# A change to a kernel

A Trainium2 kernel in raw Bass. Each change is traced through the code before it is run; then its result is given, and at the end why.

## The inputs

From the reference program:

~~~python
kernel_name = 'mk_gps_d1_gnn_r8_bff6d9'
~~~

The reference program's inputs, by name, type and shape:

~~~text
x: float32 [384, 1024]
src: int32 [12288]
dst: int32 [12288]
edge_type_5: int32 [12288]
L0_gnn_edge_type_weights: float32 [4]
L0_gnn_wq: float32 [1024, 1024]
L0_gnn_bq: float32 [1024]
L0_gnn_wk: float32 [1024, 1024]
L0_gnn_bk: float32 [1024]
L0_gnn_wv: float32 [1024, 1024]
L0_gnn_bv: float32 [1024]
L0_gnn_wiq: float32 [1024, 1024]
L0_gnn_biq: float32 [1024]
L0_gnn_wik: float32 [1024, 1024]
L0_gnn_bik: float32 [1024]
L0_gnn_wiv: float32 [1024, 1024]
L0_gnn_biv: float32 [1024]
L0_gnn_wo: float32 [1024, 1024]
L0_gnn_bo: float32 [1024]
L0_mix_Wq: float32 [1024, 1024]
L0_mix_bq: float32 [1024]
L0_mix_Wk: float32 [1024, 1024]
L0_mix_bk: float32 [1024]
L0_mix_Wv: float32 [1024, 1024]
L0_mix_bv: float32 [1024]
L0_mix_Wo: float32 [1024, 1024]
L0_mix_bo: float32 [1024]
L0_ffn_base_W: float32 [1024, 1024]
L0_ffn_base_b: float32 [1024]
L0_ffn_disc_mu: float32 [8, 1024]
L0_ffn_disc_sigma: float32 [8, 1024]
L0_ffn_down_W: float32 [8, 1024, 64]
L0_ffn_down_b: float32 [8, 64]
L0_ffn_up_W: float32 [8, 64, 1024]
L0_ffn_up_b: float32 [8, 1024]
L0_ffn_conv_W: float32 [8, 1024, 1024]
L0_ffn_conv_b: float32 [8, 1024]
~~~

## The kernel

This version passes the check below. Parts that the changes do not touch are left out, as marked.

~~~python
from contextlib import ExitStack
import concourse.bass as bass
from concourse import mybir
F32 = mybir.dt.float32
F32R = mybir.dt.float32r
I32 = mybir.dt.int32
U32 = mybir.dt.uint32
ALU = mybir.AluOpType
ACT = mybir.ActivationFunctionType
X = mybir.AxisListType.X
ds = bass.ds
P = 128
N = 384
D = 1024
NT = N // P
KB = D // P
HD = 64
HALF = 512
E = 12288
CH = E // P
CJ = 3
STEPS = CH // CJ
STREAMS = 4
DEEP = CH // STREAMS
QUARTERS = (1, 2, 3, 0)
DEAD = 262144.0
EXPERTS = 8
R = 64
EPS = 1e-5
SCALE = 1.0 / HD ** 0.5
ABSENT = -1e30
SLOTS = 3
WARM = 21
FILL = 4
FIRST = 32
QUAD = 32
NQ = P // QUAD
JOBS = 40
SPARE = 4
A_SLOTS = (0, 1, 2, SLOTS + SPARE - 1)
A_USES = [(A_SLOTS[a % 4], a // 4) for a in range(FIRST)]
A_BANKS = (0, 1, 6, 7)
DEPTH = len(A_SLOTS) - 1
def slot_use(r):
    return r % SLOTS, FIRST // 4 + r // SLOTS
V2_JOBS = ((0, 1, 2, 3), (5, 6, 7, 8))
K2_FIRST = 4
def pair_jobs(j):
    first = 9 + 4 * j
    if j == KB - 1:
        return None, first + 1, first, first + 2
    return first, first + 1, first + 2, first + 3
TAIL = [slot_use(JOBS + b) for b in range(23)]
SPARE_FIRST = (0, 0, 0, FIRST // 4)
C_USES = TAIL[:16]
E_USES = [(SLOTS + n, SPARE_FIRST[n]) for n in range(SPARE)] + TAIL[16:20]
V_USES = [(SLOTS + n, SPARE_FIRST[n] + 1) for n in range(SPARE)] + TAIL[20:23] + [(SLOTS, 2)]
BIAS_ROW = 96
def score_bank(h, t):
    return 1 if h and t == NT - 1 else 2 + 3 * h + t
V2_BANKS = ((2, 3, 4), (5, 6, 7))
C_BANKS = ((3, 4, 6), (0, 5, 2))
E_BANKS = ((3, 2, 6), (0, 4, 5))
V_BANKS = (1, 7)
LN_BANKS = ((6, 4, 2), (6, 4, 0))
C_ID, C_TRI, C_ONES, C_EIDX, C_ONE, C_ALL = 0, 128, 256, 384, 392, 520
def gps_layer(nc, x, out, weights, conv, down, upT, up_b, down_b, conv_b, disc, bias_cols,
              rows, edge_weights, edge_rows, edge_cols, consts):
    with ExitStack() as ctx:
        def sb(name, shape, dt):
            return ctx.enter_context(nc.sbuf_tensor(name, shape, dt))
        def sem(name):
            return ctx.enter_context(nc.semaphore(name))
        key_dram = nc.dram_tensor("key_dram", [CH, P], F32, kind="Internal").ap()
        turn_dram = [nc.dram_tensor(f"turn{h}", [P, NT * N], F32, kind="Internal").ap() for h in range(2)]
        tables = [nc.dram_tensor(f"table{g}", [N * N, 1], F32, kind="Internal").ap() for g in range(STREAMS)]
# ... lines 77 to 86 left out
        U = sb("U", [P, 6 * D], F32)
        x_rows = U[:, 0:NT * D].rearrange("p (t d) -> p t d", t=NT)
# ... lines 89 to 105 left out
        cst = sb("cst", [P, C_ALL], F32)
# ... lines 107 to 133 left out
        PS = ctx.enter_context(nc.psum_tensor("PS", [P, 8, HALF], F32))
        raw += [V2[:].rearrange("p k n -> p (k n)")[:, n * D:(n + 1) * D] for n in range(3)]
        raw += [mask[:].rearrange("p t n -> p (t n)")[:, 0:D]]
        for part, k_tile, p_tile in ((w_hi, T1[0], probT[0]), (w_lo, T1[1], probT[1])):
# ... lines 138 to 140 left out
        k2f = U[:, NT * D:2 * NT * D]
        blank = Q2[:, 0:NT, :]
        bare = U[:, 4608:4608 + NT * P].rearrange("p (t n) -> p t n", t=NT)
        bias_rows = k2f[BIAS_ROW:BIAS_ROW + 2, 0:D]
        raw_down = k2f[:, D:D + KB * R].rearrange("p (k r) -> p k r", k=KB)
        raw_up = k2f[:, D + 512:D + 512 + KB * R].rearrange("p (k r) -> p k r", k=KB)
        raw_upb = k2f[:, 2 * D:2 * D + KB]
        raw_downb = k2f[:, 2 * D + 8:2 * D + 9]
        h_low = k2f[:, 2 * D + 16:2 * D + 16 + N]
        h_sum = k2f[:, 2 * D + 400:2 * D + 400 + N]
# ... lines 151 to 153 left out
        t0h = T0[0][:].rearrange("p k n -> p (k n)")
        t0l = T0[1][:].rearrange("p k n -> p (k n)")
        wd = t0h[:, 0:KB * P].rearrange("p (k m) -> p k m", k=KB)
        hT = [t0h[:, D:D + N], t0h[:, D + N:D + 2 * N]]
        aug = [t0l[:, c * D:(c + 1) * D].rearrange("p (k m) -> p k m", k=KB) for c in range(2)]
        pc = [T2[c][:].rearrange("p k n -> p (k n)")[:, 0:D] for c in range(2)]
        disc_in = sb("disc_in", [P, 2, EXPERTS, KB], F32)
# ... lines 161 to 251 left out
        small_in = sem("small_in")
        convb_in = sem("convb_in")
        down_hi = sem("down_hi")
        down_ready = sem("down_ready")
        aug_hi = sem("aug_hi")
        aug_ready = sem("aug_ready")
        aug_zero = sem("aug_zero")
        hdown_done = sem("hdown_done")
        hlow_ready = sem("hlow_ready")
        h_step = sem("h_step")
        hT_hi = sem("hT_hi")
        hT_ready = sem("hT_ready")
        pc_hi = sem("pc_hi")
        base_in = sem("base_in")
        pc_zero = sem("pc_zero")
        bias_hi = sem("bias_hi")
        bias_ready = sem("bias_ready")
        pc_ready = sem("pc_ready")
        y_done = sem("y_done")
        y_ready = sem("y_ready")
        stored = sem("stored")
        block = ctx.enter_context(nc.Block())
        @block.sync
        def _(sp):
            def load_weights(slot, use, src):
                sp.wait_ge(lo_ready[slot], use + 1)
                sp.dma_start(raw[slot][:], src).then_inc(w_in[slot], 16)
            for t in range(NT):
                sp.dma_start(x_rows[:, t, 0:HALF], x[t * P:(t + 1) * P, 0:HALF]).then_inc(x_in[t][0], 16)
            sp.wait_ge(x_in[1][0], 16)
            load_weights(*A_USES[0], weights[0])
            sp.wait_ge(x_in[2][0], 16)
            load_weights(*A_USES[1], weights[1])
            sp.dma_start(cst[:, C_TRI:C_ALL], consts[:, C_TRI:C_ALL]).then_inc(cst_in, 16)
            sp.dma_start(erow_i, edge_rows).then_inc(edges_in, 16)
            sp.dma_start(ecol_i, edge_cols).then_inc(edges_in, 16)
# ... lines 288 to 304 left out
            def blocks_out(j, h):
                sp.wait_ge(block_ready, j * 6 + 3 * h + 3)
                if j:
                    sp.wait_ge(turned_in[h], 64 * j)
                sp.dma_start(turn_dram[h], blocks).then_inc(block_out, 16)
            def turned_back(j, h):
                sp.wait_ge(block_out, 16 * (2 * j + h + 1))
                if h and j:
                    sp.wait_ge(pT_ready, 2 * j)
                for c in range(NQ):
                    sp.dma_start(landing[h][c * QUAD:(c + 1) * QUAD, :].rearrange("j (a y) -> j a y", a=NQ),
                                 turn_dram[h].rearrange("(a j) (c y) -> c j a y", a=NQ, c=NQ)[c]
                                 ).then_inc(turned_in[h], 16)
# ... lines 318 to 337 left out
            for e in range(4, 8):
                load_weights(*E_USES[e], weights[72 + 16 + e])
            sp.wait_ge(x2_turned, NT)
            sp.dma_start(bias_rows[0:1, :], rows[2:3, :]).then_inc(base_in, 16)
            sp.wait_ge(idx_ready, 1)
            expert = sp.value_load(pick_i[0:1, 0:1], min_val=0, max_val=EXPERTS - 1)
            sp.dma_start(raw_down, down[ds(expert, 1)].rearrange("a p k r -> (a p) k r")).then_inc(small_in, 16)
            sp.dma_start(raw_up, upT[ds(expert, 1)].rearrange("a p k r -> (a p) k r")).then_inc(small_in, 16)
            sp.dma_start(raw_upb, up_b[ds(expert, 1)].rearrange("a p k -> (a p) k")).then_inc(small_in, 16)
            sp.dma_start(raw_downb[0:R, :], down_b[ds(expert, 1)].rearrange("a r o -> (a r) o")).then_inc(small_in, 16)
            sp.dma_start(bias_rows[1:2, :], conv_b[ds(expert, 1)]).then_inc(convb_in, 16)
            for b, (s, use) in enumerate(V_USES):
                load_weights(s, use, conv[ds(expert * 8 + b, 1)].rearrange("a p n -> (a p) n"))
            for half in range(2):
                c = slice(half * HALF, (half + 1) * HALF)
                for t in range(NT):
                    sp.wait_ge(y_ready, half * NT + t + 1)
                    sp.dma_start(out[t * P:(t + 1) * P, c], x_rows[:, t, c]).then_inc(stored, 16)
            sp.wait_ge(stored, 16 * 2 * NT)
        @block.gpsimd
        def _(pool):
            def split_lo(slot, use):
                pool.wait_ge(hi_ready[slot], use + 1)
                pool.tensor_tensor(w_lo[slot][:], raw[slot][:], w_hi[slot][:].bitcast(F32),
                                   ALU.subtract).then_inc(lo_ready[slot], 1)
            pool.dma_start(ew[:], edge_weights.partition_broadcast(P)).then_inc(ew_in, 16)
            given = [(lo_ready[s], 1) for s in range(SLOTS + SPARE)] + [
                (w_used[s], 1) for s in range(SLOTS + SPARE)] + [
# ... lines 366 to 377 left out
            for k in range(CH):
# ... lines 379 to 381 left out
                pool.indirect_dma_start(
                    tables[g], bass.IndirectOffsetOnAxis(ap=where[:, k:k + 1], axis=0),
                    evalue[:, k:k + 1], None, bounds_check=N * N - 1,
                    oob_is_err=False).then_inc(scattered[g], 16)
            for g, into in enumerate([mask[:]] + later):
                pool.wait_ge(scattered[g], 16 * (DEEP + 1))
# ... lines 388 to 391 left out
            def mix_lo(j):
                pool.wait_ge(mh_ready, j + 1)
                pool.tensor_tensor(T2[1][:, j, :], mix_v, T2[0][:, j, :].bitcast(F32),
                                   ALU.subtract).then_inc(ml_ready, 1)
            def out_lo(j):
                pool.wait_ge(oh_ready, j + 1)
                high, low = (T0[c][:, j, :].rearrange("p (t a i) -> p a t i", t=NT, a=NQ) for c in range(2))
                pool.tensor_tensor(low, attn_o.rearrange("p (a t i) -> p a t i", t=NT, a=NQ), high.bitcast(F32),
                                   ALU.subtract).then_inc(ol_ready, 1)
            def values(j):
                mine = v2_rows[:, :, j * P:(j + 1) * P].rearrange("p t (h d) -> p t h d", h=2)
                pool.wait_ge(v_copied, 2 * NT)
                if j:
                    pool.wait_ge(pv_done, 2 * j)
                pool.tensor_copy(vs[:, :, :, 0:HD], mine).then_inc(vh_ready, 1)
                pool.wait_ge(vh_ready, j + 1)
                pool.tensor_tensor(vs[:, :, :, HD:P], mine, vs[:, :, :, 0:HD].bitcast(F32),
                                   ALU.subtract).then_inc(vs_ready, 1)
            for j in range(KB):
                if j:
# ... lines 412 to 419 left out
                if j == KB - 1:
                    pool.wait_ge(ql_ready, KB)
                    pool.dma_start(row_bo, rows[0:2, :].partition_broadcast(P)).then_inc(rows_in, 16)
            mix_lo(KB - 1)
            pool.wait_ge(ml_ready, KB)
            pool.wait_ge(pT_ready, KB * 2 - 1)
            pool.wait_ge(block_ready, KB * 6)
            pool.wait_ge(feat_ready, KB)
            pool.dma_start(x_rows, x.rearrange("(t p) d -> p t d", p=P)).then_inc(xr_in, 16)
            out_lo(KB - 1)
            pool.wait_ge(ol_ready, KB)
            pool.wait_ge(w_used[C_USES[15][0]], C_USES[15][1] + 2)
            pool.memset(t0l[:, 0:2 * D].bitcast(F32), 0.0).then_inc(aug_zero, 1)
            pool.wait_ge(aug_zero, 1)
            pool.memset(hT[0][R:P, :].bitcast(F32), 0.0).then_inc(aug_zero, 1)
            pool.wait_ge(aug_zero, 2)
            pool.memset(hT[1][R:P, :].bitcast(F32), 0.0).then_inc(aug_zero, 1)
            pool.wait_ge(aug_zero, 3)
            pool.memset(hT[0][R:R + 1, :].bitcast(F32), 1.0).then_inc(aug_zero, 1)
            pool.wait_ge(aug_zero, 4)
            pool.memset(hT[0][BIAS_ROW:BIAS_ROW + 2, :].bitcast(F32), 1.0).then_inc(aug_zero, 1)
            pool.wait_ge(aug_zero, 5)
            for part in range(2):
                pool.memset(pc[part][BIAS_ROW:P, :].bitcast(F32), 0.0).then_inc(pc_zero, 1)
                pool.wait_ge(pc_zero, part + 1)
            split_lo(*E_USES[7])
        @block.scalar
        def _(act):
            def split_hi(slot, use):
                act.wait_ge(w_in[slot], use * 16 + 16)
                act.wait_ge(w_used[slot], use + 1)
                act.activation(w_hi[slot][:], raw[slot][:], ACT.Copy).then_inc(hi_ready[slot], 1)
            def guess_rstd(n):
                t = n % NT
                act.wait_ge(var_ready, t + 3)
                act.activation(rstd[:, 1, t:t + 1], rstd[:, 0, t:t + 1], ACT.Sqrt).then_inc(rstd_guess, 1)
            def norm_rows(which, done):
                guess_rstd(NT * which)
                guess_rstd(NT * which + 1)
                act.wait_ge(rstd_ready, 2)
                act.activation(xn_rows[:, 1, :], x_rows[:, 1, :], ACT.Identity, scale=rstd[:, 2, 1:2],
                               bias=rstd[:, 3, 1:2]).then_inc(done, 1)
                guess_rstd(NT * which + 2)
            def turned(t, which=0):
                b = LN_BANKS[which][t]
                return PS[:, b:b + 2, :].rearrange("p b (k n) -> p (b k) n", k=4), slice(t * P, (t + 1) * P)
            for t in range(NT):
                act.dma_start(x_rows[:, t, HALF:D], x[t * P:(t + 1) * P, HALF:D]).then_inc(x_in[t][1], 16)
            act.dma_start(cst[:, 0:C_TRI], consts[:, 0:C_TRI]).then_inc(id_in, 16)
            act.wait_ge(warm_ready, 1)
            act.activation(tiny[:, 24:25], w_lo[2][:, 0:1].bitcast(F32), ACT.Sqrt)
# ... lines 471 to 477 left out
            for t in range(NT):
                act.wait_ge(xt_turned, t + 1)
                banks, r = turned(t)
                ks = slice(0, 4 if t == 2 else KB)
                act.activation(xT[0][:, ks, r], banks[:, ks, :], ACT.Copy).then_inc(xt_hi, 1)
                if t == 0:
                    split_hi(*A_USES[0])
# ... lines 485 to 492 left out
            for a in range(FIRST):
# ... lines 494 to 504 left out
                if a == KB:
                    act.wait_ge(cst_in, 16)
                    act.activation(head_ones[:], cst[:, C_ONES:C_ONES + P], ACT.Copy).then_inc(aprep, 1)
            def v2_out(half):
                slot, use = slot_use(V2_JOBS[half][3])
                for t in range(NT):
                    if half and t < NT - 1:
                        act.wait_ge(v_tile, t + 1)
                    else:
                        act.wait_ge(w_used[slot], use + 2)
                    act.activation(v2_rows[:, t, half * HALF:(half + 1) * HALF], PS[:, V2_BANKS[half][t], :],
                                   ACT.Copy).then_inc(v_copied, 1)
            def k2_hi(j, r):
                slot, use = slot_use(r)
                act.wait_ge(w_used[slot], use + 2)
                act.activation(k_part[0], PS[:, 0, 0:N], ACT.Identity,
                               bias=bias[:, 4 * KB + j:4 * KB + j + 1]).then_inc(kh_ready, 1)
            def q2_hi(j):
                if j:
                    act.wait_ge(score_done, 6 * j)
                act.activation(q_part[0][:], Q2[:, j, :], ACT.Copy).then_inc(qh_ready, 1)
# ... lines 526 to 537 left out
            def turned_hi(j, h):
                act.wait_ge(turned_in[h], 64 * (j + 1))
                act.wait_ge(pv_done, 2 * j + h)
                act.activation(probT[0][:].rearrange("p m (a x) -> p a m x", a=NQ),
                               landing[h].rearrange("p (a m x) -> p a m x", a=NQ, m=NT),
                               ACT.Copy).then_inc(pT_hi, 1)
# ... lines 544 to 547 left out
                def exps(h):
                    act.wait_ge(nmax_ready, j * 2 + (h + 1))
                    for t in range(NT):
                        act.activation(prob[:, h, t, :], prob[:, h, t, :], ACT.Exp, bias=nmax[:, h, t:t + 1],
                                       scale=SCALE, accum_out=ssum[:, h, t:t + 1]).then_inc(exp_done, 1)
                def normalise(h):
                    act.wait_ge(recip_done, j * 2 + (h + 1))
                    for t in range(NT):
                        act.activation(prob[:, h, t, :], prob[:, h, t, :], ACT.Copy,
                                       scale=rsum[:, h, t:t + 1]).then_inc(prob_ready, 1)
                def square(dst, bank, n, r):
                    slot, use = slot_use(r)
                    act.wait_ge(w_used[slot], use + 2)
                    act.activation(dst, PS[:, bank, 0:N], ACT.Square,
                                   bias=bias[:, n * KB + j:n * KB + j + 1]).then_inc(sq_done, 1)
# ... lines 563 to 595 left out
            def mix_value(j, rv):
                slot, use = slot_use(rv)
                act.wait_ge(w_used[slot], use + 2)
                if j:
                    act.wait_ge(ml_ready, j)
                act.activation(mix_v, PS[:, 1, 0:N], ACT.Identity,
                               bias=bias[:, 8 * KB + j:8 * KB + j + 1]).then_inc(mixv_ready, 1)
            def pv_copy(j, h):
                act.wait_ge(pv_done, j * 2 + (h + 1))
                if j and h == 0:
                    act.wait_ge(ol_ready, j)
                rows_in_psum = slice(64 * (1 - h), 64 * (1 - h) + 64)
                act.activation(attn_o[64 * h:64 * h + 64, :], PS[rows_in_psum, 7, 0:N],
                               ACT.Copy).then_inc(pv_copied, 1)
            def mix_hi(j):
                act.wait_ge(mix_ready, j + 2)
                act.activation(T2[0][:, j, :], mix_v, ACT.Copy).then_inc(mh_ready, 1)
            def out_hi(j):
                act.wait_ge(o_summed, j * 2 + 3)
                act.activation(T0[0][:, j, :].rearrange("p (t a i) -> p a t i", t=NT, a=NQ),
                               attn_o.rearrange("p (a t i) -> p a t i", t=NT, a=NQ), ACT.Copy).then_inc(oh_ready, 1)
            for j in range(KB):
                pair(j)
# ... lines 619 to 626 left out
            def x2_high(t):
                act.wait_ge(x2_turned, t + 1)
                banks, r = turned(t, 1)
                act.activation(xT[0][:, :, r], banks, ACT.Copy).then_inc(x2_hi, 1)
            def x2_copy(t):
                act.wait_ge(x2_done, t + 1)
                banks, r = turned(t, 1)
                act.activation(xn_T[:, :, r], banks, ACT.Copy).then_inc(x2_copied, 1)
            act.wait_ge(pv_done, 2 * KB)
            for b in range(5, 16):
# ... lines 637 to 659 left out
                act.activation(sq_junk_act, xn_T[:, k, :], ACT.Square,
                               accum_out=moments[:, 1, k:k + 1]).then_inc(moment_sq, 1)
            split_hi(*E_USES[7])
            for b in range(5):
                split_hi(*V_USES[b])
            act.wait_ge(hdown_done, 1)
            act.activation(h_low[0:R, :], PS[R:2 * R, 7, 0:N], ACT.Copy).then_inc(hlow_ready, 1)
            split_hi(*V_USES[5])
            act.wait_ge(h_step, 2)
            act.activation(hT[0][0:R, :], h_sum[0:R, :], ACT.Copy).then_inc(hT_hi, 1)
            split_hi(*V_USES[6])
            split_hi(*V_USES[7])
            for half in range(2):
                slot, use = V_USES[4 * half + 3]
                act.wait_ge(w_used[slot], use + 2)
                act.activation(pc[0][0:BIAS_ROW, half * HALF:(half + 1) * HALF], PS[0:BIAS_ROW, V_BANKS[half], :],
                               ACT.Copy).then_inc(pc_hi, 1)
        @block.vector
        def _(dve):
            normed = [0]
            def step(ins):
                normed[0] += 1
                ins.then_inc(norm_step, 1)
                dve.wait_ge(norm_step, normed[0])
            def half_stats(t, c):
                dve.bn_stats(stats[:, t, c, :], x_rows[:, t, c * HALF:(c + 1) * HALF]).then_inc(norm_step, 1)
                normed[0] += 1
            def row_stats(t):
                dve.wait_ge(norm_step, normed[0])
                step(dve.bn_aggr(mv[:, t, :], stats[:, t, :, :].rearrange("p c s -> p (c s)")))
                dve.tensor_scalar(rstd[:, 0, t:t + 1], mv[:, t, 1:2], EPS, None, ALU.add).then_inc(var_ready, 1)
            def row_norm(which, t, done):
                v, y, z, m = (rstd[:, c, t:t + 1] for c in range(4))
                dve.wait_ge(rstd_guess, t + 3)
# ... lines 694 to 700 left out
                if which or t != 1:
                    dve.tensor_scalar(xn_rows[:, t, :], x_rows[:, t, :], mv[:, t, 0:1], z,
                                      ALU.subtract, ALU.mult).then_inc(done, 1)
            def turned(t, which=0):
                b = LN_BANKS[which][t]
                return PS[:, b:b + 2, :].rearrange("p b (k n) -> p (b k) n", k=4), slice(t * P, (t + 1) * P)
            dve.memset(w_lo[2][:, 0:P + HALF].bitcast(F32), 0.0).then_inc(warm_ready, 1)
            def first_stats(t):
                for c in range(2):
                    dve.wait_ge(x_in[t][c], 16)
                    half_stats(t, c)
            def first_var(ts):
                dve.wait_ge(norm_step, normed[0])
                for t in ts:
                    dve.bn_aggr(mv[:, t, :], stats[:, t, :, :].rearrange("p c s -> p (c s)")).then_inc(norm_step, 1)
                normed[0] += len(ts)
                dve.wait_ge(norm_step, normed[0])
                c = slice(ts[0], ts[-1] + 1)
                dve.tensor_scalar(rstd[:, 0, c], mv[:, c, 1], EPS, None, ALU.add).then_inc(var_ready, 1)
            def first_roots(ts, guess):
                c = slice(ts[0], ts[-1] + 1)
                v, y, z = (rstd[:, n, c] for n in range(3))
                dve.wait_ge(rstd_guess, guess)
                step(dve.reciprocal(y, y))
                step(dve.tensor_tensor(z, y, v, ALU.mult))
                step(dve.scalar_tensor_tensor(out=z, in0=z, scalar=-0.5, in1=y, op0=ALU.mult, op1=ALU.mult))
                step(dve.scalar_tensor_tensor(out=z, in0=z, scalar=1.5, in1=y, op0=ALU.add, op1=ALU.mult))
# ... lines 728 to 736 left out
            for t in (1, 2):
                dve.tensor_scalar(xn_rows[:, t, :], x_rows[:, t, :], mv[:, t, 0:1], rstd[:, 2, t:t + 1],
                                  ALU.subtract, ALU.mult).then_inc(xn_ready, 1)
            def split_weights(slot, use):
                dve.wait_ge(hi_ready[slot], use + 1)
                dve.tensor_tensor(w_lo[slot][:], raw[slot][:], w_hi[slot][:].bitcast(F32),
                                  ALU.subtract).then_inc(lo_ready[slot], 1)
# ... lines 744 to 810 left out
            def default_diagonal():
                dve.wait_ge(first_mask_in, 16)
                dve.wait_ge(id_in, 16)
                for t in range(NT):
                    dve.scalar_tensor_tensor(out=bare[:, t, :], in0=mask[:, t, t * P:(t + 1) * P], scalar=ABSENT,
                                             in1=ident, op0=ALU.is_equal, op1=ALU.mult).then_inc(diag_step, 1)
                dve.wait_ge(diag_step, NT)
                for t in range(NT):
                    dve.copy_predicated(mask[:, t, t * P:(t + 1) * P], bare[:, t, :].bitcast(U32),
                                        ew[:, 3:4].broadcast_to([P, P])).then_inc(diag_step, 1)
                dve.wait_ge(diag_step, 2 * NT)
            def merge_table(g):
                dve.wait_ge(table_in[g], 16)
                dve.tensor_scalar(present, later[g], ABSENT, None, ALU.not_equal).then_inc(mask_step, 1)
                dve.wait_ge(mask_step, 2 * g + 1)
                dve.copy_predicated(mask[:].rearrange("p t n -> p (t n)"),
                                    present.bitcast(U32).rearrange("p t n -> p (t n)"),
                                    later[g].rearrange("p t n -> p (t n)")).then_inc(mask_step, 1)
                dve.wait_ge(mask_step, 2 * g + 2)
# ... lines 830 to 842 left out
            def k2_lo(j):
                dve.wait_ge(kh_ready, j + 1)
                dve.scalar_tensor_tensor(out=k_part[1], in0=PS[:, 0, 0:N],
                                         scalar=bias[:, 4 * KB + j:4 * KB + j + 1], in1=k_part[0].bitcast(F32),
                                         op0=ALU.add, op1=ALU.subtract).then_inc(kl_ready, 1)
            def q2_lo(j):
                dve.wait_ge(qh_ready, j + 1)
                dve.tensor_tensor(q_part[1][:], Q2[:, j, :], q_part[0][:].bitcast(F32),
                                  ALU.subtract).then_inc(ql_ready, 1)
# ... lines 852 to 862 left out
            def pv_sum(j, h):
                r = slice(64 * h, 64 * h + 64)
                dve.wait_ge(pv_copied, j * 2 + (h + 1))
                dve.scalar_tensor_tensor(out=attn_o[r, :], in0=PS[r, 7, 0:N],
                                         scalar=bias[r, 5 * KB + j:5 * KB + j + 1], in1=attn_o[r, :],
                                         op0=ALU.add, op1=ALU.add).then_inc(o_summed, 1)
            def turned_lo(j, h):
                dve.wait_ge(pT_hi, 2 * j + h + 1)
                dve.tensor_tensor(probT[1][:].rearrange("p m (a x) -> p a m x", a=NQ),
                                  landing[h].rearrange("p (a m x) -> p a m x", a=NQ, m=NT),
                                  probT[0][:].rearrange("p m (a x) -> p a m x", a=NQ).bitcast(F32),
                                  ALU.subtract).then_inc(pT_ready, 1)
# ... lines 875 to 890 left out
                def reciprocals(h):
                    dve.wait_ge(exp_done, j * 6 + (3 * h + 3))
                    dve.reciprocal(rsum[:, h, :], ssum[:, h, :]).then_inc(recip_done, 1)
                def turn_blocks(h):
                    dve.wait_ge(block_out, 16 * (2 * j + h))
                    for t in range(NT):
                        dve.wait_ge(prob_ready, j * 6 + 3 * h + t + 1)
                        dve.transpose(blocks.rearrange("p (c m t i) -> p t m c i", c=NQ, m=NT, t=NT)[:, t],
                                      prob[:, h, t, :].rearrange("p (m c i) -> p m c i", m=NT, c=NQ)
                                      ).then_inc(block_ready, 1)
# ... lines 901 to 937 left out
            def add_rows(r):
                if r:
                    dve.wait_ge(res_ready, r * NT)
                for t in range(NT):
                    dve.tensor_tensor(x_rows[:, t, :], x_rows[:, t, :], row_bo[:, r, :], ALU.add).then_inc(res_ready, 1)
            def add_sums(half, t):
                c = slice(half * HALF, (half + 1) * HALF)
                if half and t < NT - 1:
                    dve.wait_ge(c_done, t + 1)
                else:
                    slot, use = C_USES[8 * half + 7]
                    dve.wait_ge(w_used[slot], use + 2)
                dve.tensor_tensor(x_rows[:, t, c], PS[:, C_BANKS[half][t], :], x_rows[:, t, c],
                                  ALU.add).then_inc(x2_ready, 1)
            def x2_low(t):
                dve.wait_ge(x2_hi, t + 1)
                banks, r = turned(t, 1)
                dve.tensor_tensor(xT[1][:, :, r], banks, xT[0][:, :, r].bitcast(F32),
                                  ALU.subtract).then_inc(x2_done, 1)
            for b in range(5, 16):
                split_weights(*C_USES[b])
# ... lines 959 to 985 left out
            dve.wait_ge(x2_copied, NT)
            dve.tensor_reduce(moments[:, 0, :], xn_T, X, ALU.add).then_inc(moment_done, 1)
            for k in range(3):
                if k:
# ... lines 990 to 993 left out
            def lstep(ins):
                ls[0] += 1
                ins.then_inc(loss_step, 1)
                dve.wait_ge(loss_step, ls[0])
# ... lines 998 to 1014 left out
            lstep(dve.tensor_scalar(loss[:, 4, 0:1], loss[:, 4, 0:1], float(EXPERTS - 1), None, ALU.min))
            dve.tensor_copy(pick_i[:], loss[:, 4, 0:1]).then_inc(idx_ready, 1)
            dve.wait_ge(small_in, 64)
            dve.wait_ge(aug_zero, 5)
            dve.tensor_copy(wd[:, :, 0:R], raw_down).then_inc(down_hi, 1)
            dve.tensor_copy(aug[0][:, :, 0:R], raw_up).then_inc(aug_hi, 1)
            dve.tensor_copy(aug[0][:, :, R:R + 1], raw_upb.unsqueeze(2)).then_inc(aug_hi, 1)
            dve.wait_ge(down_hi, 1)
            dve.tensor_tensor(wd[:, :, R:P], raw_down, wd[:, :, 0:R].bitcast(F32), ALU.subtract).then_inc(down_ready, 1)
            dve.wait_ge(aug_hi, 2)
            dve.tensor_tensor(aug[1][:, :, 0:R], raw_up, aug[0][:, :, 0:R].bitcast(F32), ALU.subtract).then_inc(aug_ready, 1)
            dve.tensor_tensor(aug[1][:, :, R:R + 1], raw_upb.unsqueeze(2), aug[0][:, :, R:R + 1].bitcast(F32),
                              ALU.subtract).then_inc(aug_ready, 1)
            def split_p(half):
                c = slice(half * HALF, (half + 1) * HALF)
                dve.wait_ge(pc_hi, half + 1)
                dve.tensor_tensor(pc[1][0:BIAS_ROW, c], PS[0:BIAS_ROW, V_BANKS[half], :],
                                  pc[0][0:BIAS_ROW, c].bitcast(F32), ALU.subtract).then_inc(pc_ready, 1)
            split_weights(*V_USES[0])
            dve.wait_ge(convb_in, 16)
            dve.wait_ge(base_in, 16)
            dve.wait_ge(pc_zero, 2)
            dve.tensor_copy(pc[0][BIAS_ROW:BIAS_ROW + 2, :], bias_rows).then_inc(bias_hi, 1)
            dve.wait_ge(bias_hi, 1)
            dve.tensor_tensor(pc[1][BIAS_ROW:BIAS_ROW + 2, :], bias_rows,
                              pc[0][BIAS_ROW:BIAS_ROW + 2, :].bitcast(F32), ALU.subtract).then_inc(bias_ready, 1)
            for b in (1, 2, 3):
                split_weights(*V_USES[b])
            dve.wait_ge(hlow_ready, 1)
            dve.tensor_tensor(h_sum[0:R, :], PS[0:R, 7, 0:N], h_low[0:R, :], ALU.add).then_inc(h_step, 1)
            dve.wait_ge(h_step, 1)
            dve.tensor_scalar(h_sum[0:R, :], h_sum[0:R, :], raw_downb[0:R, :], 0.0, ALU.add, ALU.max).then_inc(h_step, 1)
            split_weights(*V_USES[4])
            split_weights(*V_USES[5])
            dve.wait_ge(hT_hi, 1)
            dve.tensor_tensor(hT[1][0:R, :], h_sum[0:R, :], hT[0][0:R, :].bitcast(F32), ALU.subtract).then_inc(hT_ready, 1)
            split_weights(*V_USES[6])
            split_weights(*V_USES[7])
            split_p(0)
            split_p(1)
            def final_rows(half):
                c = slice(half * HALF, (half + 1) * HALF)
                for t in range(NT):
                    dve.wait_ge(y_done, half * NT + t + 1)
                    dve.tensor_tensor(x_rows[:, t, c], PS[:, E_BANKS[half][t], :], x_rows[:, t, c],
                                      ALU.add).then_inc(y_ready, 1)
            final_rows(0)
            final_rows(1)
        @block.tensor
        def _(pe):
            def turn(t, turned, which=0, halves=False):
                for k in range(KB):
                    last = pe.transpose(PS[:, LN_BANKS[which][t] + k // 4, (k % 4) * P:(k % 4 + 1) * P],
                                        xn_rows[:, t, k * P:(k + 1) * P], ident)
                    if halves and k == 3:
                        last.then_inc(turned, 1)
                last.then_inc(turned, 1)
            def column_job(slot, use, src, bank):
                o = PS[:, bank, 0:N]
                pe.wait_ge(hi_ready[slot], use + 1)
                for part in range(2):
                    for k in range(KB):
                        pe.matmul(o, w_hi[slot][:, k * P:(k + 1) * P], src[part][:, k, :],
                                  start=(k == 0 and part == 0), stop=False)
                pe.wait_ge(lo_ready[slot], use + 2)
                for k in range(KB):
                    wl = w_lo[slot][:, k * P:(k + 1) * P]
                    last = pe.matmul(o, wl, src[0][:, k, :], start=False, stop=(k == KB - 1))
                last.then_inc(w_used[slot], 1)
            def rows_of(bank, src, weights_in, part, slot, kp, k2, t, start, stop):
                return pe.matmul(bank, src[part][:, 2 * kp + k2, t * P:(t + 1) * P],
                                 weights_in[slot][:, k2 * HALF:(k2 + 1) * HALF], start=start, stop=stop)
            def row_block(slot, use, src, banks, kp, first, final=False):
                pe.wait_ge(hi_ready[slot], use + 1)
                for part in range(2):
                    for k2 in range(2):
                        for t in range(NT):
                            rows_of(banks[t], src, w_hi, part, slot, kp, k2, t,
                                    first and part == 0 and k2 == 0, False)
                pe.wait_ge(lo_ready[slot], use + 2)
                for k2 in range(2):
                    for t in range(NT):
                        last = rows_of(banks[t], src, w_lo, 0, slot, kp, k2, t, False, final and k2 == 1)
                last.then_inc(w_used[slot], 1)
# ... lines 1099 to 1126 left out
            def first_part(r, ks):
                for k in ks:
                    pe.matmul(PS[:, A_BANKS[0], r], w_hi[A_SLOTS[0]][:, k * P:(k + 1) * P],
                              xT[0][:, k, r], start=(r.start == 0 and k == 0), stop=False)
            def whole_part(a, wide, part, start, stop):
                for k in range(KB):
                    last = pe.matmul(PS[:, A_BANKS[a], 0:N], wide[A_SLOTS[a]][:, k * P:(k + 1) * P],
                                     xT[part][:, k, :], start=(start and k == 0), stop=(stop and k == KB - 1))
                return last
# ... lines 1136 to 1186 left out
            def pv(j, h):
                pe.wait_ge(pT_ready, j * 2 + (h + 1))
                pe.wait_ge(vs_ready, j + 1)
                pe.wait_ge(o_summed, j * 2 + (h + 1))
                for m in range(NT):
                    for part in range(2):
                        last = pe.matmul(PS[:, 7, 0:N], vs[:, m, h, :], probT[part][:, m, :],
                                         start=(m == 0 and part == 0), stop=(m == NT - 1 and part == 1))
                last.then_inc(pv_done, 1)
            def coefficients(j):
                pe.wait_ge(feat_hi, j + 1)
                pe.matmul(PS[:, 0, 0:N], head_ones[:], feat[0], start=True, stop=False)
                pe.wait_ge(feat_ready, j + 1)
                pe.matmul(PS[:, 0, 0:N], head_ones[:], feat[1], start=False, stop=True).then_inc(coeff_done, 1)
            pe.wait_ge(aprep, 3)
            for j in range(KB):
# ... lines 1203 to 1258 left out
            for b in range(4):
                row_block(*E_USES[4 + b], xT, [PS[:, n, :] for n in E_BANKS[1]], b, b == 0)
                if b == 0:
                    pe.wait_ge(cst_in, 16)
                    pe.wait_ge(loss_step, 7)
                    pe.matmul(PS[:, 7, 0:EXPERTS], ones_f32, loss[:, 0, :], start=True, stop=True).then_inc(loss_sum, 1)
            def y_sums(half):
                c = slice(half * HALF, (half + 1) * HALF)
                pe.wait_ge(pc_ready, half + 1)
                for t in range(NT):
                    r = slice(t * P, (t + 1) * P)
                    o = PS[:, E_BANKS[half][t], :]
                    pe.matmul(o, hT[0][:, r], pc[0][:, c], start=False, stop=False)
                    pe.matmul(o, hT[1][:, r], pc[0][:, c], start=False, stop=False)
                    pe.matmul(o, hT[0][:, r], pc[1][:, c], start=False, stop=True).then_inc(y_done, 1)
            def x_down():
                pe.wait_ge(down_ready, 1)
                for k in range(KB):
                    for part in range(2):
                        last = pe.matmul(PS[:, 7, 0:N], wd[:, k, :], xT[part][:, k, :],
                                         start=(k == 0 and part == 0), stop=(k == KB - 1 and part == 1))
                last.then_inc(hdown_done, 1)
            x_down()
            pe.wait_ge(aug_ready, 2)
            for b, (s, use) in enumerate(V_USES):
                half, kp = b // 4, b % 4
                o = PS[:, V_BANKS[half], :]
# ... lines 1286 to 1295 left out
                                     start=False, stop=(kp == 3 and k2 == 1))
                last.then_inc(w_used[s], 1)
            pe.wait_ge(hT_ready, 1)
            pe.wait_ge(bias_ready, 1)
            y_sums(0)
            y_sums(1)
def columns(w):
    return w.reshape(KB, P, KB, P).transpose(2, 1, 0, 3).reshape(KB, P, D)
def halves(w):
    return w.reshape(4, 2, P, 2, HALF).transpose(3, 0, 2, 1, 4).reshape(8, P, D)
def kernel(**inputs):
# ... lines 1307 to 1326 left out
    consts = np.zeros((P, C_ALL), np.float32)
    consts[:, C_ID:C_ID + P] = np.eye(P)
    consts[:, C_TRI:C_TRI + P] = lane[None, :] > lane[:, None]
    consts[:, C_ONES:C_ONES + P] = lane[None, :] // HD == lane[:, None] // HD
    consts[:, C_EIDX:C_EIDX + EXPERTS] = np.arange(EXPERTS)
    consts[:, C_ONE:C_ONE + P] = 1.0
    arrays = {
        "x": a["x"],
        "weights": weights,
        "conv": conv,
# ... lines 1337 to 1351 left out
    args = {k: nc.dram_tensor(k, v.shape, mybir.dt.from_np(v.dtype), kind="ExternalInput").ap()
            for k, v in arrays.items()}
    out = nc.dram_tensor("out", (N, D), F32, kind="ExternalOutput").ap()
# ... lines 1355 to 1358 left out
~~~

## The check

Each version is built for the chip and then run in the instruction-level simulator with its race detector on. The run must end, and the outputs must be finite and agree with the reference within bounds. A version can fail by a data race, a semaphore race, a deadlock, NaN or inf, wrong values, a read of memory that it has not written, or a refusal by the build. The simulator fills memory that was never written with NaN and refuses most reads of bytes that still belong to an earlier tile.

## Change 1, to the kernel above

~~~diff
--- before.py
+++ after.py
@@ -55,7 +55,8 @@
 C_USES = TAIL[:16]
 E_USES = [(SLOTS + n, SPARE_FIRST[n]) for n in range(SPARE)] + TAIL[16:20]
 V_USES = [(SLOTS + n, SPARE_FIRST[n] + 1) for n in range(SPARE)] + TAIL[20:23] + [(SLOTS, 2)]
-BIAS_ROW = 96
+SIDE_ROW = 96
+SIDE_ROWS = 5
 def score_bank(h, t):
     return 1 if h and t == NT - 1 else 2 + 3 * h + t
 V2_BANKS = ((2, 3, 4), (5, 6, 7))
@@ -63,7 +64,7 @@
 E_BANKS = ((3, 2, 6), (0, 4, 5))
 V_BANKS = (1, 7)
 LN_BANKS = ((6, 4, 2), (6, 4, 0))
-C_ID, C_TRI, C_ONES, C_EIDX, C_ONE, C_ALL = 0, 128, 256, 384, 392, 520
+C_ID, C_TRI, C_ONES, C_EIDX, C_ONE, C_PART, C_ALL = 0, 128, 256, 384, 392, 520, 521
 def gps_layer(nc, x, out, weights, conv, down, upT, up_b, down_b, conv_b, disc, bias_cols,
               rows, edge_weights, edge_rows, edge_cols, consts):
     with ExitStack() as ctx:
@@ -141,7 +142,10 @@
         k2f = U[:, NT * D:2 * NT * D]
         blank = Q2[:, 0:NT, :]
         bare = U[:, 4608:4608 + NT * P].rearrange("p (t n) -> p t n", t=NT)
-        bias_rows = k2f[BIAS_ROW:BIAS_ROW + 2, 0:D]
+        side = slice(SIDE_ROW, SIDE_ROW + SIDE_ROWS)
+        bias_rows = k2f[side, 0:D]
+        part_of = cst[side, C_PART:C_PART + 1]
+        spill = k2f[:, D:D + HALF]
         raw_down = k2f[:, D:D + KB * R].rearrange("p (k r) -> p k r", k=KB)
         raw_up = k2f[:, D + 512:D + 512 + KB * R].rearrange("p (k r) -> p k r", k=KB)
         raw_upb = k2f[:, 2 * D:2 * D + KB]
@@ -154,7 +158,7 @@
         t0h = T0[0][:].rearrange("p k n -> p (k n)")
         t0l = T0[1][:].rearrange("p k n -> p (k n)")
         wd = t0h[:, 0:KB * P].rearrange("p (k m) -> p k m", k=KB)
-        hT = [t0h[:, D:D + N], t0h[:, D + N:D + 2 * N]]
+        h_main, h_side = t0h[:, D:D + N], t0h[:, D + N:D + 2 * N]
         aug = [t0l[:, c * D:(c + 1) * D].rearrange("p (k m) -> p k m", k=KB) for c in range(2)]
         pc = [T2[c][:].rearrange("p k n -> p (k n)")[:, 0:D] for c in range(2)]
         disc_in = sb("disc_in", [P, 2, EXPERTS, KB], F32)
@@ -255,7 +259,13 @@
         down_ready = sem("down_ready")
         aug_hi = sem("aug_hi")
         aug_ready = sem("aug_ready")
-        aug_zero = sem("aug_zero")
+        aug_again = sem("aug_again")
+        side_const = sem("side_const")
+        h_low_in = sem("h_low_in")
+        h_copied = sem("h_copied")
+        pc_row = sem("pc_row")
+        y_spilt = sem("y_spilt")
+        y_added = sem("y_added")
         hdown_done = sem("hdown_done")
         hlow_ready = sem("hlow_ready")
         h_step = sem("h_step")
@@ -338,21 +348,22 @@
             for e in range(4, 8):
                 load_weights(*E_USES[e], weights[72 + 16 + e])
             sp.wait_ge(x2_turned, NT)
-            sp.dma_start(bias_rows[0:1, :], rows[2:3, :]).then_inc(base_in, 16)
+            sp.dma_start(bias_rows[0:3, :], rows[2, :].partition_broadcast(3)).then_inc(base_in, 16)
             sp.wait_ge(idx_ready, 1)
             expert = sp.value_load(pick_i[0:1, 0:1], min_val=0, max_val=EXPERTS - 1)
             sp.dma_start(raw_down, down[ds(expert, 1)].rearrange("a p k r -> (a p) k r")).then_inc(small_in, 16)
             sp.dma_start(raw_up, upT[ds(expert, 1)].rearrange("a p k r -> (a p) k r")).then_inc(small_in, 16)
             sp.dma_start(raw_upb, up_b[ds(expert, 1)].rearrange("a p k -> (a p) k")).then_inc(small_in, 16)
             sp.dma_start(raw_downb[0:R, :], down_b[ds(expert, 1)].rearrange("a r o -> (a r) o")).then_inc(small_in, 16)
-            sp.dma_start(bias_rows[1:2, :], conv_b[ds(expert, 1)]).then_inc(convb_in, 16)
+            for n in (3, 4):
+                sp.dma_start(bias_rows[n:n + 1, :], conv_b[ds(expert, 1)]).then_inc(convb_in, 16)
             for b, (s, use) in enumerate(V_USES):
                 load_weights(s, use, conv[ds(expert * 8 + b, 1)].rearrange("a p n -> (a p) n"))
-            for half in range(2):
+            for half, t, done, count in ((0, 0, y_ready, 1), (0, 2, y_ready, 2), (1, 0, y_ready, 3),
+                                         (0, 1, y_added, 1), (1, 1, y_ready, 4), (1, 2, y_ready, 5)):
                 c = slice(half * HALF, (half + 1) * HALF)
-                for t in range(NT):
-                    sp.wait_ge(y_ready, half * NT + t + 1)
-                    sp.dma_start(out[t * P:(t + 1) * P, c], x_rows[:, t, c]).then_inc(stored, 16)
+                sp.wait_ge(done, count)
+                sp.dma_start(out[t * P:(t + 1) * P, c], x_rows[:, t, c]).then_inc(stored, 16)
             sp.wait_ge(stored, 16 * 2 * NT)
         @block.gpsimd
         def _(pool):
@@ -429,20 +440,21 @@
             out_lo(KB - 1)
             pool.wait_ge(ol_ready, KB)
             pool.wait_ge(w_used[C_USES[15][0]], C_USES[15][1] + 2)
-            pool.memset(t0l[:, 0:2 * D].bitcast(F32), 0.0).then_inc(aug_zero, 1)
-            pool.wait_ge(aug_zero, 1)
-            pool.memset(hT[0][R:P, :].bitcast(F32), 0.0).then_inc(aug_zero, 1)
-            pool.wait_ge(aug_zero, 2)
-            pool.memset(hT[1][R:P, :].bitcast(F32), 0.0).then_inc(aug_zero, 1)
-            pool.wait_ge(aug_zero, 3)
-            pool.memset(hT[0][R:R + 1, :].bitcast(F32), 1.0).then_inc(aug_zero, 1)
-            pool.wait_ge(aug_zero, 4)
-            pool.memset(hT[0][BIAS_ROW:BIAS_ROW + 2, :].bitcast(F32), 1.0).then_inc(aug_zero, 1)
-            pool.wait_ge(aug_zero, 5)
-            for part in range(2):
-                pool.memset(pc[part][BIAS_ROW:P, :].bitcast(F32), 0.0).then_inc(pc_zero, 1)
-                pool.wait_ge(pc_zero, part + 1)
+            pool.memset(h_side[R:P, :].bitcast(F32), 0.0).then_inc(side_const, 1)
+            pool.wait_ge(side_const, 1)
+            pool.memset(h_side[R:R + 1, :].bitcast(F32), 1.0).then_inc(side_const, 1)
+            pool.wait_ge(side_const, 2)
+            pool.memset(h_side[side, :].bitcast(F32), 1.0).then_inc(side_const, 1)
+            pool.wait_ge(side_const, 3)
+            pool.memset(pc[1][SIDE_ROW:P, :].bitcast(F32), 0.0).then_inc(pc_zero, 1)
+            pool.wait_ge(pc_zero, 1)
             split_lo(*E_USES[7])
+            pool.wait_ge(hT_hi, 1)
+            pool.tensor_copy(h_side[0:R, :], h_main[0:R, :].bitcast(F32)).then_inc(h_copied, 1)
+            pool.wait_ge(h_low_in, 2)
+            pool.memset(h_main[R:R + 1, :].bitcast(F32), 1.0).then_inc(hT_ready, 1)
+            pool.wait_ge(y_spilt, 1)
+            pool.tensor_tensor(x_rows[:, 1, 0:HALF], spill, x_rows[:, 1, 0:HALF], ALU.add).then_inc(y_added, 1)
         @block.scalar
         def _(act):
             def split_hi(slot, use):
@@ -660,20 +672,28 @@
                 act.activation(sq_junk_act, xn_T[:, k, :], ACT.Square,
                                accum_out=moments[:, 1, k:k + 1]).then_inc(moment_sq, 1)
             split_hi(*E_USES[7])
+            act.wait_ge(small_in, 64)
+            act.activation(aug[0][:, :, R + 1:P], raw_up[:, :, 1:R], ACT.Copy).then_inc(aug_again, 1)
             for b in range(5):
                 split_hi(*V_USES[b])
             act.wait_ge(hdown_done, 1)
             act.activation(h_low[0:R, :], PS[R:2 * R, 7, 0:N], ACT.Copy).then_inc(hlow_ready, 1)
             split_hi(*V_USES[5])
             act.wait_ge(h_step, 2)
-            act.activation(hT[0][0:R, :], h_sum[0:R, :], ACT.Copy).then_inc(hT_hi, 1)
+            act.activation(h_main[0:R, :], h_sum[0:R, :], ACT.Copy).then_inc(hT_hi, 1)
             split_hi(*V_USES[6])
             split_hi(*V_USES[7])
             for half in range(2):
                 slot, use = V_USES[4 * half + 3]
                 act.wait_ge(w_used[slot], use + 2)
-                act.activation(pc[0][0:BIAS_ROW, half * HALF:(half + 1) * HALF], PS[0:BIAS_ROW, V_BANKS[half], :],
-                               ACT.Copy).then_inc(pc_hi, 1)
+                c = slice(half * HALF, (half + 1) * HALF)
+                act.activation(pc[0][:, c], PS[:, V_BANKS[half], :], ACT.Copy).then_inc(pc_hi, 1)
+                act.wait_ge(bias_ready, 1)
+                act.wait_ge(pc_hi, half + 1)
+                act.activation(pc[1][SIDE_ROW:SIDE_ROW + 1, c], pc[0][0:1, c].bitcast(F32),
+                               ACT.Copy).then_inc(pc_row, 1)
+            act.wait_ge(y_done, 2)
+            act.activation(spill, PS[:, E_BANKS[0][1], :], ACT.Copy).then_inc(y_spilt, 1)
         @block.vector
         def _(dve):
             normed = [0]
@@ -1015,7 +1035,6 @@
             lstep(dve.tensor_scalar(loss[:, 4, 0:1], loss[:, 4, 0:1], float(EXPERTS - 1), None, ALU.min))
             dve.tensor_copy(pick_i[:], loss[:, 4, 0:1]).then_inc(idx_ready, 1)
             dve.wait_ge(small_in, 64)
-            dve.wait_ge(aug_zero, 5)
             dve.tensor_copy(wd[:, :, 0:R], raw_down).then_inc(down_hi, 1)
             dve.tensor_copy(aug[0][:, :, 0:R], raw_up).then_inc(aug_hi, 1)
             dve.tensor_copy(aug[0][:, :, R:R + 1], raw_upb.unsqueeze(2)).then_inc(aug_hi, 1)
@@ -1025,19 +1044,22 @@
             dve.tensor_tensor(aug[1][:, :, 0:R], raw_up, aug[0][:, :, 0:R].bitcast(F32), ALU.subtract).then_inc(aug_ready, 1)
             dve.tensor_tensor(aug[1][:, :, R:R + 1], raw_upb.unsqueeze(2), aug[0][:, :, R:R + 1].bitcast(F32),
                               ALU.subtract).then_inc(aug_ready, 1)
+            dve.wait_ge(aug_again, 1)
+            dve.tensor_tensor(aug[1][:, :, R + 1:P], raw_up[:, :, 1:R], aug[0][:, :, R + 1:P].bitcast(F32),
+                              ALU.subtract).then_inc(aug_ready, 1)
             def split_p(half):
                 c = slice(half * HALF, (half + 1) * HALF)
                 dve.wait_ge(pc_hi, half + 1)
-                dve.tensor_tensor(pc[1][0:BIAS_ROW, c], PS[0:BIAS_ROW, V_BANKS[half], :],
-                                  pc[0][0:BIAS_ROW, c].bitcast(F32), ALU.subtract).then_inc(pc_ready, 1)
+                dve.tensor_tensor(pc[1][0:SIDE_ROW, c], PS[0:SIDE_ROW, V_BANKS[half], :],
+                                  pc[0][0:SIDE_ROW, c].bitcast(F32), ALU.subtract).then_inc(pc_ready, 1)
             split_weights(*V_USES[0])
-            dve.wait_ge(convb_in, 16)
+            dve.wait_ge(convb_in, 32)
             dve.wait_ge(base_in, 16)
-            dve.wait_ge(pc_zero, 2)
-            dve.tensor_copy(pc[0][BIAS_ROW:BIAS_ROW + 2, :], bias_rows).then_inc(bias_hi, 1)
+            dve.wait_ge(pc_zero, 1)
+            dve.tensor_copy(pc[1][side, :], bias_rows).then_inc(bias_hi, 1)
             dve.wait_ge(bias_hi, 1)
-            dve.tensor_tensor(pc[1][BIAS_ROW:BIAS_ROW + 2, :], bias_rows,
-                              pc[0][BIAS_ROW:BIAS_ROW + 2, :].bitcast(F32), ALU.subtract).then_inc(bias_ready, 1)
+            dve.scalar_tensor_tensor(out=pc[1][side, :], in0=pc[1][side, :].bitcast(F32), scalar=part_of, in1=bias_rows,
+                                     op0=ALU.mult, op1=ALU.add).then_inc(bias_ready, 1)
             for b in (1, 2, 3):
                 split_weights(*V_USES[b])
             dve.wait_ge(hlow_ready, 1)
@@ -1047,19 +1069,23 @@
             split_weights(*V_USES[4])
             split_weights(*V_USES[5])
             dve.wait_ge(hT_hi, 1)
-            dve.tensor_tensor(hT[1][0:R, :], h_sum[0:R, :], hT[0][0:R, :].bitcast(F32), ALU.subtract).then_inc(hT_ready, 1)
+            dve.tensor_tensor(h_main[R:P, :], h_sum[0:R, :], h_main[0:R, :].bitcast(F32), ALU.subtract).then_inc(h_low_in, 1)
+            dve.wait_ge(side_const, 3)
+            dve.tensor_tensor(h_side[SIDE_ROW:SIDE_ROW + 1, :], h_sum[0:1, :], h_main[0:1, :].bitcast(F32),
+                              ALU.subtract).then_inc(h_low_in, 1)
             split_weights(*V_USES[6])
             split_weights(*V_USES[7])
+            def final_rows(half, t):
+                c = slice(half * HALF, (half + 1) * HALF)
+                dve.wait_ge(y_done, half * NT + t + 1)
+                dve.tensor_tensor(x_rows[:, t, c], PS[:, E_BANKS[half][t], :], x_rows[:, t, c],
+                                  ALU.add).then_inc(y_ready, 1)
             split_p(0)
+            final_rows(0, 0)
             split_p(1)
-            def final_rows(half):
-                c = slice(half * HALF, (half + 1) * HALF)
-                for t in range(NT):
-                    dve.wait_ge(y_done, half * NT + t + 1)
-                    dve.tensor_tensor(x_rows[:, t, c], PS[:, E_BANKS[half][t], :], x_rows[:, t, c],
-                                      ALU.add).then_inc(y_ready, 1)
-            final_rows(0)
-            final_rows(1)
+            final_rows(0, 2)
+            for t in range(NT):
+                final_rows(1, t)
         @block.tensor
         def _(pe):
             def turn(t, turned, which=0, halves=False):
@@ -1262,15 +1288,12 @@
                     pe.wait_ge(cst_in, 16)
                     pe.wait_ge(loss_step, 7)
                     pe.matmul(PS[:, 7, 0:EXPERTS], ones_f32, loss[:, 0, :], start=True, stop=True).then_inc(loss_sum, 1)
-            def y_sums(half):
-                c = slice(half * HALF, (half + 1) * HALF)
-                pe.wait_ge(pc_ready, half + 1)
-                for t in range(NT):
-                    r = slice(t * P, (t + 1) * P)
-                    o = PS[:, E_BANKS[half][t], :]
-                    pe.matmul(o, hT[0][:, r], pc[0][:, c], start=False, stop=False)
-                    pe.matmul(o, hT[1][:, r], pc[0][:, c], start=False, stop=False)
-                    pe.matmul(o, hT[0][:, r], pc[1][:, c], start=False, stop=True).then_inc(y_done, 1)
+            def y_main(half, t):
+                pe.matmul(PS[:, E_BANKS[half][t], :], h_main[:, t * P:(t + 1) * P],
+                          pc[0][:, half * HALF:(half + 1) * HALF], start=False, stop=False)
+            def y_side(half, t):
+                pe.matmul(PS[:, E_BANKS[half][t], :], h_side[:, t * P:(t + 1) * P],
+                          pc[1][:, half * HALF:(half + 1) * HALF], start=False, stop=True).then_inc(y_done, 1)
             def x_down():
                 pe.wait_ge(down_ready, 1)
                 for k in range(KB):
@@ -1279,7 +1302,7 @@
                                          start=(k == 0 and part == 0), stop=(k == KB - 1 and part == 1))
                 last.then_inc(hdown_done, 1)
             x_down()
-            pe.wait_ge(aug_ready, 2)
+            pe.wait_ge(aug_ready, 3)
             for b, (s, use) in enumerate(V_USES):
                 half, kp = b // 4, b % 4
                 o = PS[:, V_BANKS[half], :]
@@ -1296,9 +1319,19 @@
                                      start=False, stop=(kp == 3 and k2 == 1))
                 last.then_inc(w_used[s], 1)
             pe.wait_ge(hT_ready, 1)
-            pe.wait_ge(bias_ready, 1)
-            y_sums(0)
-            y_sums(1)
+            pe.wait_ge(h_copied, 1)
+            pe.wait_ge(pc_ready, 1)
+            pe.wait_ge(pc_row, 1)
+            for t in range(NT):
+                y_main(0, t)
+                y_side(0, t)
+            pe.wait_ge(pc_hi, 2)
+            for t in range(NT):
+                y_main(1, t)
+            pe.wait_ge(pc_ready, 2)
+            pe.wait_ge(pc_row, 2)
+            for t in range(NT):
+                y_side(1, t)
 def columns(w):
     return w.reshape(KB, P, KB, P).transpose(2, 1, 0, 3).reshape(KB, P, D)
 def halves(w):
@@ -1330,6 +1363,7 @@
     consts[:, C_ONES:C_ONES + P] = lane[None, :] // HD == lane[:, None] // HD
     consts[:, C_EIDX:C_EIDX + EXPERTS] = np.arange(EXPERTS)
     consts[:, C_ONE:C_ONE + P] = 1.0
+    consts[[SIDE_ROW + 2, SIDE_ROW + 4], C_PART] = -1.0
     arrays = {
         "x": a["x"],
         "weights": weights,
~~~

### Trace

1. The hunks in order.
   - Names: `BIAS_ROW` becomes `SIDE_ROW`, and `SIDE_ROWS = 5` is added. `C_PART` = 520 and `C_ALL` = 521, so `cst` gains one column.
   - Views: `bias_rows` is now partitions 96..100. `part_of` and `spill` are new (`spill` is `k2f[:, D:D+512]`). `hT` becomes `h_main` and `h_side`.
   - Semaphores: `aug_zero` goes and seven are added.
   - SP: base bias to three rows, conv bias to two, stores reordered.
   - Pool: new memsets, a copy of `h_main`, the ones row, and an add into `x_rows`.
   - ACT: `aug[0]` columns 65..127, full `pc[0]`, row 96 of `pc[1]`, `spill`.
   - DVE: one wait removed, `aug[1]` extended, biases formed in `pc[1]`, low parts of h written, final rows reordered.
   - PE: two products per tile in place of three, `aug_ready` raised to 3.
   - Host: `consts` rows 98 and 100 of the new column are -1.

2. Algebra of the two products.
   - `aug[0][:, :, R + 1:P]` copies `raw_up[:, :, 1:R]`, so rows 65..127 of the V result repeat rows 1..63.
   - `h_main` holds h-high in 0..63, one in 64 and h-low of rows 1..63 in 65..127. Against `pc[0]` this gives high×high, the up bias and low×high except row 0.
   - `h_side` holds h-high in 0..63 and one in 64, which meet P-low. Rows 65..95 are zero.
   - Row 96 is h-low of row 0 and meets `pc[1]` row 96, which ACT fills from `pc[0][0:1, c]`. That supplies the missing product.
   - Rows 97..100 are ones against bias parts, and 101..127 are zero. All three former products are present.

3. Are the bias parts right? `part_of` over 96..100 is 0, 0, -1, 0, -1.
   - `tensor_copy(pc[1][side, :], bias_rows)` gives the rounded value, and the next instruction computes rounded×part + bias.
   - Row 97 is base high, 98 base low, 99 conv high, 100 conv low. Row 96 is replaced later.
   - `dve.wait_ge(bias_hi, 1)` separates the pair, which the Trainium skill's VectorE page requires between a write and a same-engine read.
   - The two SBUF tensor inputs and the pointer scalar all start at partition 96, one quadrant.

4. Who writes column 520 of `cst`? `consts[:, C_TRI:C_ALL]` includes it and signals `cst_in`. ACT waits `cst_in` before `head_ones`, signals `aprep`, and PE waits `aprep` before the head loop. DVE has since waited on ACT and PE results, so the read is ordered. `np.zeros` supplies the other entries.

5. Does removing `dve.wait_ge(aug_zero, 5)` expose T0 to PE reads by the C jobs? `add_sums` for half 1, last tile waits `w_used[slot], use + 2` of `C_USES[15]` on DVE, ahead of the statistics, so DVE is already past the last read. Pool no longer writes `t0l` zeros, so no WAW remains. ACT's write to `aug[0]` follows `small_in` = 64, whose DMAs follow `idx_ready` from DVE. The chain covers ACT too.

6. Is every element of `aug` written without the memset? In both parts, columns 0..63, 64 and 65..127 are written. The shapes [128, 8, 63] agree. PE waits `aug_ready` 3: two old increments plus the new one. The V matmul lines are partly left out, but `o` spans all 128 partitions and `pc[0]` is read from it.

7. Does `act.wait_ge(small_in, 64)` stall the machine? ACT has already issued `split_hi(*E_USES[7])`. The next jobs load `conv[ds(expert * 8 + b, 1)]`, so they needed `idx_ready` anyway. `small_in` gets 4×16 from SP without any ACT step after this point. DVE then takes `aug_again`, and `V_USES[0]` follows. No cycle arises here.

8. h writes.
   - ACT writes `h_main[0:R]` and signals `hT_hi`. DVE writes `h_main[R:P]`, 64 partitions from 64, with both inputs from partition 0.
   - It then waits `side_const` 3 and writes `h_side` row 96. `h_low_in` reaches 2.
   - Pool waits for 2 before overwriting row 64 with ones, so DVE's low row 0 there is replaced in order.
   - `h_copied` is Pool's copy after `hT_hi`. PE waits `hT_ready` and `h_copied`, which also imply the earlier Pool memsets, since each had its own wait.

9. `pc` writes.
   - Pool zeroes `pc[1][96:128]` (`pc_zero` 1), DVE writes 96..100 (`bias_ready`), ACT waits `bias_ready` and writes row 96, and DVE writes 0..95. The order is explicit where ranges overlap.
   - ACT's own read of `pc[0][0:1, c]` has `act.wait_ge(pc_hi, half + 1)` before it.
   - `bias_ready` on DVE comes before V jobs 1..7, while ACT reaches its wait after V7's split. It cannot block on it.
   - DVE's bank read in `split_p` follows `pc_hi`, so banks 1 and 7 are never shared by the two readers.

10. The closing sequence.
    - PE takes half 0 after `pc_ready` 1 and `pc_row` 1. Neither needs `split_p(1)`, so `final_rows(0, 0)` waiting `y_done` 1 before it is safe.
    - Then `pc_hi` 2 comes from ACT, `y_main` runs on banks 0, 4, 5, and `pc_ready` 2 follows DVE's row (0, 0).
    - `y_done` counts: 1, 2, 3 for half 0, 4, 5, 6 for half 1. The waits use `half * NT + t + 1`.
    - ACT reads bank 2 after `y_done` 2, DVE reads banks 3 and 6, and PE is writing 0, 4, 5. No bank is shared. The tensor engine page of the Trainium skill says matmuls complete in program order, so these counts name the right tiles.

11. `spill` overlaps `raw_down`. Is it still read? DVE's last use of it signals `down_ready`, which PE waits before `x_down`, well before `y_done` 2. The `raw_up` range starts at D+512, just past `spill`. Pool then waits `y_spilt` and adds SBUF to SBUF, so it does not touch PSUM. DVE skips tile (0, 1), and its older writes there precede PE's `y_done` through `pc_ready`.

12. Stores. DVE's `y_ready` order is (0,0), (0,2), (1,0), (1,1), (1,2), counts 1..5. The SP table uses 1, 2, 3, 4, 5 for the same tiles and `y_added` 1 for (0,1). Six stores give `stored` 96, the final wait.

13. Bias DMAs. `rows[2, :].partition_broadcast(3)` gives three rows of D, matching `bias_rows[0:3, :]`. It follows `x2_turned` NT. `convb_in` gets 2×16 and the wait is 32. New start partitions of the Pool, ACT and DVE operands are 0, 64 and 96, with counts that fit. The `cst` growth is 4 bytes a partition, so no sum is called for.

14. Weighing. No disagreeing count, unwritten operand or unordered overlap appears in the printed lines. The riskiest new access is row 64 of `h_main`, written by DVE and again by Pool; `pool.wait_ge(h_low_in, 2)` closes it. The residual risk is in the left-out V loop and in the reuse of the names `side` or `spill` in unseen lines. The forecast is a pass.

Verdict before the run: it passes the check (chance of passing: 88 in 100).

### Result

The version passed the check. It also gave the right result on a Trainium2 chip.

## Why change 1 passed

A near version failed with a data race:

~~~text
PsumBankConflict: PSUM bank conflict (core 0): DVE READ(PS) and the earlier Activation READ(PS) both use PSUM bank 1, partitions 0-31, and nothing orders them: the earlier instruction is Activation instruction #376 and engine DVE is only synchronized with Activation instructions through #375.
Prior Instruction I-2108 : ACT Activation wait:S[bias_ready]>=1 out=[dt.float32r@T2_lo_set+294912:[[3072, 1], [1, 512]]] in=[dt.float32@PS_set+512:[[4096, 1], [1, 512]], 0, 1, 0] func=ActivationFunctionType.Copy  update:S[pc_row]++1
[cut]
~~~

From that version to this one:

~~~diff
--- before.py
+++ after.py
@@ -690,5 +690,6 @@
                 act.activation(pc[0][:, c], PS[:, V_BANKS[half], :], ACT.Copy).then_inc(pc_hi, 1)
                 act.wait_ge(bias_ready, 1)
-                act.activation(pc[1][SIDE_ROW:SIDE_ROW + 1, c], PS[0:1, V_BANKS[half], :],
+                act.wait_ge(pc_hi, half + 1)
+                act.activation(pc[1][SIDE_ROW:SIDE_ROW + 1, c], pc[0][0:1, c].bitcast(F32),
                                ACT.Copy).then_inc(pc_row, 1)
             act.wait_ge(y_done, 2)
~~~

The easiest place to break is PSUM bank 1, then bank 7, after the V products. ACT copies the bank to `pc[0]` and signals `pc_hi`. DVE's `split_p` waits only `dve.wait_ge(pc_hi, half + 1)` and then reads the same bank.

In the near version ACT's second instruction, the one that fills row 96 of `pc[1]`, also read `PS[0:1, V_BANKS[half], :]`. The message names it: Activation #376 reads bank 1 and updates `pc_row`, while DVE is synchronized only through #375. Partitions 0-31 of that bank then have two readers that nothing orders.

The passing version reads `pc[0][0:1, c].bitcast(F32)` in SBUF, so ACT's last read of each half's V bank is the copy that `pc_hi` reports. Since that copy now produces the operand, `act.wait_ge(pc_hi, half + 1)` is added between the two ACT instructions.

The deciding rule is on the Trainium skill's PSUM page: two different engines must not access one bank and 32-partition quadrant at once, reads against reads included. The message agrees. No chip result is given for the near version.

The trace in hindsight. The forecast was right. Step 9 decided it: the added wait on `pc_hi` covers ACT's SBUF read, and DVE's bank read follows `pc_hi`. 

Step 14 ranked row 64 of `h_main` as the riskiest access, while the near version broke at the bank reads that step 9 closes.

Step 6 rests on the left-out V loop and on the shape of `o`. Step 4 leans on `aprep`, whose other increments are left out. The pass settles these doubts, and the unseen uses of `side` and `spill`, for the simulator; the right result on the chip is a separate run.

To carry over. When a change adds an ACT instruction after the one whose semaphore releases DVE to a PSUM bank, check that the added one does not read that bank with nothing to order it against DVE's read, and, where it reads the SBUF copy instead, that a wait or an explicit drain stands between the copy and that read.
